# Shifted-patch tokenizer, gated long-convolution mixer and tree feedforward layer

A Trainium2 kernel in raw Bass, and a series of changes to it. Each change is traced through the code, then its result is given.

The kernel works on 128 images, one per partition, in four phases, the first three of which all five engines close together with `leave`. In the first phase 14 bands of 14 patches are transposed into PSUM banks 0 to 3, split into high and low parts by ScalarE and VectorE, multiplied into banks 4 and 5, copied to `praw`, and normalized in `finish`. The second phase takes 50 batches of four tokens through a norm, projections, a short convolution and a gate, and stores the results to scratch memory; the third runs the long convolution in 24 channel groups, and the fourth mixes, adds the residual and applies the tree feedforward. Most working buffers come in pairs indexed by parity. Named semaphores order producers and consumers, with counts that grow by a fixed number per token, band or batch.

## The inputs

The reference program's inputs, by name, type and shape:

~~~text
x: float32 [128, 224, 224, 3]
cls_tok: float32 [1, 1, 192]
L0_tok_gamma: float32 [3840]
L0_tok_beta: float32 [3840]
L0_tok_W: float32 [3840, 192]
L0_tok_b: float32 [192]
L0_attn_w_in: float32 [192, 768]
L0_attn_b_in: float32 [768]
L0_attn_w_filt: float32 [64, 192]
L0_attn_b_filt: float32 [192]
L0_attn_w_short: float32 [192, 1, 3]
L0_attn_b_short: float32 [192]
L0_attn_w_out: float32 [192, 192]
L0_attn_b_out: float32 [192]
L0_ffn_weights_in: float32 [21, 192]
L0_ffn_weights_out: float32 [21, 192]
~~~

## The kernel

This version passes the check below. Parts that the changes do not touch are left out, as marked.

~~~python
import numpy as np
import concourse.bass as bass
from concourse import mybir
F32 = mybir.dt.float32
F32R = mybir.dt.float32r
ALU = mybir.AluOpType
ACT = mybir.ActivationFunctionType
AXIS = mybir.AxisListType
NIMG, IMG, CH, PATCH, DIM = 128, 224, 3, 16, 192
GRID = IMG // PATCH
NTOK = GRID * GRID + 1
QUAD = 4
NBATCH = -(-NTOK // QUAD)
PTOK = NBATCH * QUAD
HALF = DIM // 2
ROWF = IMG * CH
LEAD, PITCH = 4, 680
BAND = PATCH + 2
PXF = PATCH * CH
NFEAT = PATCH * PATCH * 5 * CH
NSHIFT = 5
RINGF = PXF + 2 * CH
PATF = BAND * RINGF
NCHUNK = 8
COPY_POOL = (3, 8, 13)
PATCH_SLOT = [2 if w in COPY_POOL else (w - sum(v < w for v in COPY_POOL)) % 2 for w in range(GRID)]
WCOL = DIM + 2
KROW = NFEAT // 128
HCOL = DIM + 3
SPAD = NTOK // 2
# ... lines 31 to 33 left out
HANK = TAP0 + NTOK
GPADW = 424
CG = 8
NGROUP = DIM // CG
FFREQ = 64
NODES, NODEX = 21, 32
DIMN = DIM + NODEX
INNER = 15
TOK_EPS, LN_EPS = 1e-3, 1e-5
PIXEL_OF = ((0, 0), (0, -1), (0, 1), (-1, 0), (1, 0))
COPY_GAP = 1200
COPY_AT = [s * COPY_GAP + 111 - (di + 1) * RINGF - (dj + 1) * CH for s, (di, dj) in enumerate(PIXEL_OF)]
# ... lines 46 to 57 left out
def build(nc, x, cls_tok, gamma, beta, W, tok_b, w_in, b_in, w_filt, b_filt, w_short, b_short,
          w_out, b_out, wn_in, wn_out, c_basis, c_count, out):
    def dram(name, shape):
        return nc.dram_tensor(name, shape, F32, kind="Internal").ap()
# ... lines 62 to 68 left out
        def __init__(self, start):
            self.at = start
        def take(self, name, shape, dt=F32):
            size = 4 * int(np.prod(shape[1:]))
            t = nc.alloc_sbuf_tensor_at(name, shape, dt, offset=self.at)
            self.at += -(-size // 32) * 32
            return t
# ... lines 76 to 82 left out
    taps = fixed.take("taps", [HALF, 2, 3])
    taps_b = fixed.take("taps_b", [HALF, 2])
    half_neg = fixed.take("half_neg", [128, 16])
    big = fixed.at
    r1 = Region(big)
    band = [r1.take(f"band{s}", [128, BAND, PITCH]) for s in range(2)]
    wf_hi = r1.take("wf_hi", [128, NCHUNK, WCOL], F32R)
    wf_lo = r1.take("wf_lo", [128, NCHUNK, WCOL], F32R)
    xT_hi = [r1.take(f"xT_hi{s}", [128, NCHUNK, 128], F32R) for s in range(2)]
    xT_lo = [r1.take(f"xT_lo{s}", [128, NCHUNK, 128], F32R) for s in range(2)]
    praw = [r1.take(f"praw{s}", [128, GRID, WCOL]) for s in range(2)]
    htile = [r1.take(f"htile{s}", [128, GRID, HCOL]) for s in range(2)]
    prep_end = r1.at
    patch = [r1.take(f"patch{s}", [128, NCHUNK * 128]) for s in range(3)]
# ... lines 97 to 135 left out
    hin = [r2.take(f"hin{s}", [128, QUAD, HCOL]) for s in range(2)]
    xn = [r2.take(f"xn{s}", [128, QUAD, DIM]) for s in range(2)]
    xnT = [r2.take(f"xnT{s}", [HALF, 2, QUAD + 2, 128]) for s in range(2)]
    xn_hi = [r2.take(f"xn_hi{s}", [HALF + 1, 2, QUAD * 128], F32R) for s in range(2)]
    xn_lo = [r2.take(f"xn_lo{s}", [HALF + 1, 2, QUAD * 128], F32R) for s in range(2)]
    silu = [r2.take(f"silu{p}", [128, 2, DIM]) for p in range(2)]
    szv = [r2.take(f"szv{p}", [128, 2, DIMN]) for p in range(2)]
    gate = [r2.take(f"gate{s}", [128, QUAD, DIMN]) for s in range(2)]
    short = [r2.take(f"short{s}", [HALF, 2, QUAD * 128]) for s in range(2)]
    proj = [r2.take(f"proj{s}", [HALF, 2, QUAD, 128]) for s in range(2)]
    woT = zeros[0:HALF, 0:2 * (DIM + 1)].rearrange("p (h k) -> p h k", h=2)
    r3 = Region(big)
    Y = r3.take("Y", [128, PTOK, DIM])
# ... lines 149 to 174 left out
    ps = nc.alloc_psum_tensor("psum", [128, 8, 512], F32)
    S = nc.alloc_semaphore
    BIAS_STEP = 13
# ... lines 178 to 183 left out
    scaled_stored, filter_stored, shifted_loaded = S("scaled_stored"), S("filter_stored"), S("shifted_loaded")
    pads_stored, cls_stored = S("pads_stored"), S("cls_stored")
    band_loaded = [S(f"band_loaded{s}") for s in range(2)]
    ring_zeroed = S("ring_zeroed")
    patch_dve, patch_pool = S("patch_dve"), S("patch_pool")
    xT_in_psum, xT_hi_ready, xT_lo_ready = S("xT_in_psum"), S("xT_hi_ready"), S("xT_lo_ready")
    tok_in_psum, tok_copied = S("tok_in_psum"), S("tok_copied")
    core_squared, edge_squared, edges_summed = S("core_squared"), S("edge_squared"), S("edges_summed")
    tvar_ready, trstd_ready, h_ready, hstat_ready = S("tvar_ready"), S("trstd_ready"), S("h_ready"), S("hstat_ready")
    h_stored = [S(f"h_stored{s}") for s in range(2)]
    h_made, bn_made = S("h_made"), S("bn_made")
    dve_step = S("dve_step")
    pool_step = S("pool_step")
    win_loaded, win_split, win_his, win_nodes = S("win_loaded"), S("win_split"), S("win_his"), S("win_nodes")
    hin_loaded = [S(f"hin_loaded{s}") for s in range(2)]
    xn_ready, xnT_in_psum, xnT_ready, xn_hi_ready, xn_lo_ready = (
        S("xn_ready"), S("xnT_in_psum"), S("xnT_ready"), S("xn_hi_ready"), S("xn_lo_ready"))
    ones_set = S("ones_set")
    halo_ready, centre_ready, short_ready = S("halo_ready"), S("centre_ready"), S("short_ready")
    zv_in_psum, silu_ready, gate_ready = S("zv_in_psum"), S("silu_ready"), S("gate_ready")
    proj_in_psum, proj_ready = S("proj_in_psum"), S("proj_ready")
    gate_stored = [S(f"gate_stored{s}") for s in range(2)]
    short_stored = [S(f"short_stored{s}") for s in range(2)]
    proj_stored = [S(f"proj_stored{s}") for s in range(2)]
    taps_loaded = [S(f"taps_loaded{s}") for s in range(2)]
    conv_in_psum, conv_kept_act, conv_kept_dve, y_padded = (
        S("conv_in_psum"), S("conv_kept_act"), S("conv_kept_dve"), S("y_padded"))
# ... lines 211 to 220 left out
    out_stored = [S(f"out_stored{s}") for s in range(2)]
    def wait(eng, sem, value):
        if not isinstance(value, int) or value > 0:
            eng.wait_ge(sem, value)
    def hold(eng, sem, value):
        if not isinstance(value, int) or value > 0:
            eng.wait_ge(sem, value)
            if not isinstance(value, int):
                eng.sem_inc(carried, 1)
    def leave(eng, n):
        eng.drain().then_inc(phase_left, 1)
        eng.wait_ge(phase_left, 5 * n)
    def bands(eng, tile):
        for hh in range(3):
            tile(hh, hh % 2, hh // 2, hh == 0, False)
        with eng.Fori(0, (GRID - 4) // 2) as j:
            tile(2 * j + 3, 1, j + 1, False, False)
            tile(2 * j + 4, 0, j + 2, False, False)
        tile(GRID - 1, 1, (GRID - 1) // 2, False, True)
    def batches(eng, step, lag, n=NBATCH):
        def peeled(i):
            step(i, i % 2, i // 2, lambda d: 0 <= i - d < n)
        first = 4
        pairs = (n - 1 - first) // 2
        for i in range(first):
            peeled(i)
        with eng.Fori(0, pairs) as j:
            for k in range(2):
                i = first + k
                step(2 * j + i, i % 2, j + i // 2, lambda d: True)
        for i in range(first + 2 * pairs, n + lag):
            peeled(i)
    def prepared(eng):
        eng.wait_ge(prep_dve, 3)
        eng.wait_ge(prep_pool, 3)
        eng.wait_ge(filter_stored, 16)
        eng.wait_ge(cls_stored, 16)
# ... lines 258 to 273 left out
    def rep(row, n):
        return bass.AP(tensor=row.tensor, offset=row.offset, ap=[[0, n]] + [list(a) for a in row.ap])
    with nc.Block() as block:
        @block.sync
        def _(sp):
# ... lines 279 to 357 left out
            leave(sp, 1)
            sp.dma_start(win[0:HALF, :, 0:4 * DIM], w_in.rearrange("(h p) n -> p h n", p=HALF)).then_inc(win_loaded, 16)
            sp.dma_start(win[HALF:HALF + 1, 1, 0:4 * DIM], rep(b_in, 1)).then_inc(win_loaded, 16)
            def load_hin(i, s):
                sp.dma_start(hin[s][:, :, :], h_scr[:, bass.ds(QUAD * i, QUAD), :]).then_inc(hin_loaded[s], 16)
            load_hin(0, 0)
            def step2(i, s, turn, on):
                if on(0) and on(-1):
                    wait(sp, xn_ready, i)
                    load_hin(i + 1, 1 - s)
                if on(1):
                    b, p = i - 1, 1 - s
                    sp.wait_ge(short_ready, 2 * b + 2)
                    sp.dma_start(short_scr[:, :, bass.ds(QUAD * b, QUAD), :].rearrange("p h l b -> p h (l b)"),
                                 short[p][:, :, :]).then_inc(short_stored[p], 16)
                    for hf in range(2):
                        sp.wait_ge(proj_ready, 2 * b + hf + 1)
                        dst = proj_scr[bass.ds(QUAD * b, QUAD), hf * HALF:(hf + 1) * HALF, :]
                        sp.dma_start(dst.rearrange("l d b -> d l b"), proj[p][:, hf, :, :]).then_inc(proj_stored[p], 16)
                    sp.wait_ge(gate_ready, 2 * b + 2)
                    sp.dma_start(gate_scr[:, bass.ds(QUAD * b, QUAD), :], gate[p][:, :, :]).then_inc(gate_stored[p], 16)
            batches(sp, step2, 1)
            for s in range(2):
                n = NBATCH // 2
                sp.wait_ge(short_stored[s], 16 * n)
                sp.wait_ge(proj_stored[s], 32 * n)
                sp.wait_ge(gate_stored[s], 16 * n)
            leave(sp, 2)
            def load_group(g, s):
# ... lines 387 to 399 left out
            def load_gates(i, s):
                sp.dma_start(gy[s][:, :, :], gate_scr[:, bass.ds(QUAD * i, QUAD), :]).then_inc(gy_loaded[s], 16)
                sp.dma_start(sh[s][:, :, :], short_scr[:, :, bass.ds(QUAD * i + 1, QUAD), :].rearrange("p h l b -> p h (l b)"))\
                    .then_inc(gy_loaded[s], 16)
            def load_h(i, s):
                sp.dma_start(hb[s][:, :, :], h_scr[:, bass.ds(QUAD * i, QUAD), :]).then_inc(hb_loaded[s], 16)
            for i in range(2):
                load_gates(i, i)
                load_h(i, i)
            def step4(i, s, turn, on):
                if on(-2):
                    hold(sp, yT_in_psum, 2 * i + 2)
                    hold(sp, u_ready, 2 * i + 2)
                    hold(sp, lgh_ready, i + 1)
                    load_gates(i + 2, s)
                if on(2):
                    b = i - 2
                    hold(sp, out_ready, 2 * b + 2)
                    n = NTOK - QUAD * (NBATCH - 1) if isinstance(b, int) and b == NBATCH - 1 else QUAD
                    sp.dma_start(out[:, bass.ds(QUAD * b, n), :], ob[s][:, 0:n, :]).then_inc(out_stored[s], 16)
                if on(-2):
                    hold(sp, h2_ready, 2 * i + 2)
                    load_h(i + 2, s)
            batches(sp, step4, 2)
            for s in range(2):
                sp.wait_ge(out_stored[s], 16 * NBATCH // 2)
        @block.gpsimd
        def _(pool):
            nc.gpsimd.memset(ident[:, :], 0.0).then_inc(ident_set, 1)
            nc.gpsimd.memset(wf[:, :, :], 0.0).then_inc(prep_pool, 1)
            pool.wait_ge(ident_set, 1)
            nc.gpsimd.affine_select(out=ident[:, :], in_=ident[:, :], compare_op=ALU.not_equal, fill=1.0,
# ... lines 432 to 448 left out
            def rsqrt_h(hh, s):
                hold(pool, h_ready, hh + 1)
                nc.gpsimd.tensor_scalar(hvar[:, :], htile[s][:, :, DIM + 1], LN_EPS, None, ALU.add).then_inc(pool_step, 1)
                pool.wait_ge(pool_step, 2 * hh + 1)
                nc.gpsimd.tensor_tensor(htile[s][:, :, DIM + 1], hvar[:, :], half_neg[:, 0:GRID], ALU.pow).then_inc(pool_step, 1)
# ... lines 454 to 473 left out
            def step2(i, s, turn, on):
                if on(-1):
                    hold(pool, xnT_ready, 2 * i + 2)
                    hold(pool, short_ready, 2 * i)
                    nc.gpsimd.tensor_copy(xnT[1 - s][:, :, 0:2, :], xnT[s][:, :, QUAD:QUAD + 2, :]).then_inc(halo_ready, 1)
# ... lines 479 to 494 left out
            def step4(i, s, turn, on):
                if on(-2):
                    gated(i + 2, s, turn + 2)
                if on(-1):
                    nodes_of_h(i + 1, 1 - s, turn + s + 1)
                if on(0):
                    pool.wait_ge(var_ready, i + 1)
                    nc.gpsimd.tensor_tensor(rstd4[s][:, :], var4[:, :], half_neg[:, 0:QUAD], ALU.pow).then_inc(rstd_ready, 1)
            batches(pool, step4, 0)
        @block.scalar
        def _(act_e):
# ... lines 506 to 508 left out
            def tile(hh, s, turn, first, last):
                act_e.wait_ge(band_loaded[s], 16 * (turn + 1))
                for ww in range(GRID):
# ... lines 512 to 514 left out
                    if not nfirst:
                        act_e.wait_ge(tok_in_psum, n - 1)
                    k = 2 * (ww % 2)
                    nc.scalar.activation(xT_hi[ww % 2][:, :, :].rearrange("p c b -> p (c b)"),
                                         ps[:, k:k + 2, :].rearrange("p k b -> p (k b)"), ACT.Copy).then_inc(xT_hi_ready, 1)
                    if ww == 0 and not first:
                        wait(act_e, tvar_ready, hh - 1)
                    v = LEAD + PXF * ww
                    wait(act_e, core_squared, n)
                    nc.scalar.activation(sq_core, band[s][:, 1:1 + PATCH, v:v + PXF], ACT.Square,
                                         accum_out=core_sum[s][:, ww:ww + 1]).then_inc(core_squared, 1)
                    if ww == 2:
                        wait(act_e, edges_summed, 3 * hh)
                        rows = bass.AP(tensor=band[s][:, :, :].tensor, offset=band[s][:, 0, LEAD:LEAD + 1].offset,
                                       ap=[band[s][:, :, :].ap[0], [PATCH * PITCH, 2], [PITCH, 2], [1, ROWF]])
                        nc.scalar.activation(sq_rows[:, :, :, :], rows, ACT.Square).then_inc(edge_squared, 1)
                        cols = bass.AP(tensor=band[s][:, :, :].tensor, offset=band[s][:, 1, LEAD - CH:LEAD].offset,
                                       ap=[band[s][:, :, :].ap[0], [PXF, GRID + 1], [PITCH, PATCH], [1, 6]])
                        nc.scalar.activation(sq_cols[:, :, :, :], cols, ACT.Square).then_inc(edge_squared, 1)
                    if not (first and ww == 0):
                        copy_token(n - 1, s if ww else 1 - s, (ww - 1) % GRID, hh if ww else hh - 1, first)
                if last:
                    copy_token(GRID * GRID - 1, s, GRID - 1, hh, False)
            def copy_token(n, s, ww, hh, first):
                act_e.wait_ge(tok_in_psum, n + 1)
                if ww == 0 and not first:
                    wait(act_e, h_ready, hh - 1)
                nc.scalar.activation(praw[s][:, ww, :], ps[:, 4 + ww % 2, 0:WCOL], ACT.Copy).then_inc(tok_copied, 1)
            bands(act_e, tile)
            leave(act_e, 1)
            act_e.wait_ge(win_loaded, 32)
            act_e.wait_ge(win_nodes, 2)
            nc.scalar.activation(win_hi[0:HALF, 0, :], win[0:HALF, 0, :], ACT.Copy).then_inc(win_his, 1)
            nc.scalar.activation(win_hi[:, 1, :], win[:, 1, :], ACT.Copy).then_inc(win_his, 1)
            def step2(i, s, turn, on):
                if on(0):
                    for hf in range(2):
                        act_e.wait_ge(xnT_in_psum, 2 * i + hf + 1)
                        if hf == 0 and not (isinstance(i, int) and i < 2):
                            act_e.wait_ge(short_ready, 2 * i - 2)
                            act_e.wait_ge(halo_ready, 5 + i - 1)
                            act_e.wait_ge(xn_lo_ready, 2 * i - 2)
                        nc.scalar.activation(xnT[s][:, hf, 2:2 + QUAD, :], ps[0:HALF, hf, :], ACT.Copy).then_inc(xnT_ready, 1)
                    for hf in range(2):
                        act_e.wait_ge(xnT_ready, 2 * i + hf + 1)
                        if hf == 0:
                            wait(act_e, proj_in_psum, 2 * i - 2)
                            wait(act_e, zv_in_psum, 4 * i - 4)
                        nc.scalar.activation(xn_hi[s][0:HALF, hf, :], xnT[s][:, hf, 2:2 + QUAD, :], ACT.Copy).then_inc(xn_hi_ready, 1)
                    act_e.wait_ge(halo_ready, 5 + i)
                    for hf in range(2):
                        if hf == 0:
                            wait(act_e, short_stored[s], 16 * turn)
                        nc.scalar.activation(short[s][:, hf, :], xnT[s][:, hf, 1:1 + QUAD, :], ACT.Identity,
                                             bias=taps_b[:, hf:hf + 1], scale=taps[:, hf, 1:2]).then_inc(centre_ready, 1)
                if on(1):
                    b, p = i - 1, 1 - s
                    for pr_ in range(2):
                        act_e.wait_ge(zv_in_psum, 4 * b + 2 * pr_ + 1)
                        nc.scalar.activation(silu[pr_][:, :, :], ps[:, 2 + 3 * pr_:4 + 3 * pr_, 0:DIM], ACT.Silu).then_inc(silu_ready, 1)
                        if pr_ == 0:
                            for hf in range(2):
                                act_e.wait_ge(proj_in_psum, 2 * b + hf + 1)
                                if hf == 0:
                                    wait(act_e, proj_stored[p], 32 * (turn - 1 if s == 0 else turn))
                                nc.scalar.activation(proj[p][:, hf, :, :], ps[0:HALF, hf, :], ACT.Copy).then_inc(proj_ready, 1)
            batches(act_e, step2, 1)
            leave(act_e, 2)
            with act_e.Fori(0, NGROUP // 2) as j:
                for s in range(2):
                    g = 2 * j + s
                    act_e.wait_ge(conv_in_psum, 2 * g + 1)
                    v = ps[:, 4 * s:4 * s + 2, 0:2 * NTOK].rearrange("p k (c l) -> p l k c", c=2)[:, ::-1, :, :]
                    dst = Y[:, 0:NTOK, bass.ds(CG * g, 4)].rearrange("p l (k c) -> p l k c", k=2)
                    nc.scalar.activation(dst, v, ACT.Copy).then_inc(conv_kept_act, 1)
            leave(act_e, 3)
            def step4(i, s, turn, on):
                if on(1):
                    b = i - 1
                    act_e.wait_ge(coefT_in_psum, b + 1)
                    wait(act_e, node_in_psum, 2 * b)
                    nc.scalar.activation(coefT[:, :], ps[:, 4, 0:128], ACT.Copy).then_inc(coefT_ready, 1)
                if on(0):
                    act_e.wait_ge(logit_ready, i + 1)
                    act_e.wait_ge(rstd_ready, i + 1)
                    wait(act_e, coef_ready, i)
                    for q in range(QUAD):
                        nc.scalar.activation(gel[:, q, :], logit[:, q, :], ACT.Gelu,
                                             scale=rstd4[s][:, q:q + 1]).then_inc(gel_ready, 1)
            batches(act_e, step4, 1)
        @block.vector
        def _(dve):
            count = [0]
            def own(ins):
                count[0] += 1
                ins.then_inc(dve_step, 1)
                dve.wait_ge(dve_step, count[0])
# ... lines 612 to 641 left out
            for s in range(2, NSHIFT):
                own(nc.vector.tensor_tensor(wf[:, :, 0:DIM], wf[:, :, 0:DIM], w_sh[:, s, :, :], ALU.add))
            for j in range(NCHUNK):
                own(nc.vector.scalar_tensor_tensor(wf[:, j, 0:DIM], csum[:, :], cnt_neg[:, j:j + 1], wf[:, j, 0:DIM],
                                                   ALU.mult, ALU.add))
            own(nc.vector.tensor_copy(wf[:, :, DIM], cnt[:, :]))
            own(nc.vector.tensor_copy(wf_hi[:, :, :], wf[:, :, :]))
            own(nc.vector.tensor_tensor(wf_lo[:, :, :], wf[:, :, :], wf_hi[:, :, :].bitcast(F32), ALU.subtract))
            dve.drain().then_inc(prep_dve, 1)
            chain = count[0]
            CHAIN = 9
            def dve_patch(hh, s, turn, ww):
                if ww == 0:
                    dve.wait_ge(band_loaded[s], 16 * (turn + 1))
                if ww not in COPY_POOL:
                    lay_out(nc.vector, GRID * hh + ww, s, ww).then_inc(patch_dve, 1)
            def tile(hh, s, turn, first, last):
                if first:
                    dve_patch(hh, s, turn, 0)
                for ww in range(GRID):
# ... lines 662 to 667 left out
                    if not (first and ww < 2):
                        dve.wait_ge(tok_in_psum, n - 1)
                    k = 2 * (ww % 2)
                    nc.vector.tensor_tensor(xT_lo[ww % 2][:, :, :].rearrange("p c b -> p (c b)"),
                                            ps[:, k:k + 2, :].rearrange("p k b -> p (k b)"),
                                            xT_hi[ww % 2][:, :, :].rearrange("p c b -> p (c b)").bitcast(F32),
                                            ALU.subtract).then_inc(xT_lo_ready, 1)
                    if ww == 4:
                        edge_sums(hh, s)
                    if not first:
                        finish(hh - 1, 1 - s, ww)
                if last:
                    for ww in range(GRID):
                        finish(hh, s, ww)
            def link(ins, hh, k):
                ins.then_inc(dve_step, 1)
                dve.wait_ge(dve_step, chain + CHAIN * hh + k + 1)
            def edge_sums(hh, s):
                dve.wait_ge(edge_squared, 2 * hh + 2)
                nc.vector.tensor_reduce(row_sum[:, :, :, :], sq_rows[:, :, :, :].rearrange("p a b (w f) -> p a b w f", f=PXF),
                                        AXIS.X, ALU.add).then_inc(edges_summed, 1)
                for side in range(2):
                    nc.vector.tensor_reduce(col_sum[:, side, :], sq_cols[:, :, :, CH * side:CH * side + CH],
                                            AXIS.XY, ALU.add).then_inc(edges_summed, 1)
            def finish(hh, s, ww):
                if ww == 0:
                    dve.wait_ge(core_squared, GRID * hh + GRID)
                    dve.wait_ge(edges_summed, 3 * hh + 3)
                    dve.wait_ge(tok_copied, GRID * hh + GRID)
                    link(nc.vector.tensor_tensor(sum_a[:, :], row_sum[:, 0, 0, :], row_sum[:, 0, 1, :], ALU.subtract), hh, 0)
                    link(nc.vector.tensor_tensor(sum_b[:, :], row_sum[:, 1, 1, :], row_sum[:, 1, 0, :], ALU.subtract), hh, 1)
                    link(nc.vector.tensor_tensor(col_dif[:, :], col_sum[:, 0, :], col_sum[:, 1, :], ALU.subtract), hh, 2)
                    link(nc.vector.tensor_tensor(sum_a[:, :], sum_a[:, :], sum_b[:, :], ALU.add), hh, 3)
                    link(nc.vector.tensor_tensor(sum_b[:, :], col_dif[:, 0:GRID], col_dif[:, 1:GRID + 1], ALU.subtract), hh, 4)
                    link(nc.vector.scalar_tensor_tensor(sum_a[:, :], core_sum[s][:, :], 5.0, sum_a[:, :], ALU.mult, ALU.add), hh, 5)
                    link(nc.vector.tensor_tensor(sum_a[:, :], sum_a[:, :], sum_b[:, :], ALU.add), hh, 6)
                    link(nc.vector.tensor_tensor(musq[:, :], praw[s][:, :, DIM], praw[s][:, :, DIM], ALU.mult), hh, 7)
                    link(nc.vector.scalar_tensor_tensor(sum_a[:, :], sum_a[:, :], 1.0 / NFEAT, musq[:, :], ALU.mult, ALU.subtract), hh, 8)
                    wait(dve, trstd_ready, hh)
                    nc.vector.tensor_scalar(tvar[:, :], sum_a[:, :], 0.0, TOK_EPS, ALU.max, ALU.add).then_inc(tvar_ready, 1)
                end = ww == GRID - 1
                if ww == 2:
                    dve.wait_ge(trstd_ready, hh + 1)
                    if not isinstance(hh, int) or hh >= 2:
                        dve.wait_ge(h_stored[s], 16 * slot_turn(hh, s))
                for w in FINISH[0][ww]:
                    nc.vector.scalar_tensor_tensor(htile[s][:, w, 0:DIM], praw[s][:, w, 0:DIM], trstd[s][:, w:w + 1],
                                                   tok_bias[:, :], ALU.mult, ALU.add).then_inc(h_made, 1)
                for w in FINISH[1][ww]:
                    dve.wait_ge(h_made, GRID * hh + w + 1)
                    nc.vector.bn_stats(bn6[:, w, :], htile[s][:, w, 0:DIM]).then_inc(bn_made, 1)
                if FINISH[2][ww]:
                    hold(dve, bn_made, GRID * hh + FINISH[2][ww][-1] + 1)
                for w in FINISH[2][ww]:
                    ins = nc.vector.bn_aggr(htile[s][:, w, DIM:DIM + 2], bn6[:, w, :])
                if end:
                    ins.then_inc(h_ready, 1)
# ... lines 725 to 728 left out
            FINISH = [[[w for w in range(GRID) if min(first_slice[w] + d, GRID - 1) == ww] for ww in range(GRID)]
# ... lines 730 to 741 left out
            def norm(i, s, turn):
# ... lines 743 to 745 left out
                for q in range(QUAD):
                    ins = nc.vector.tensor_scalar(xn[s][:, q, :], hin[s][:, q, 0:DIM], hin[s][:, q, DIM:DIM + 1],
                                                  hin[s][:, q, DIM + 1:DIM + 2], ALU.subtract, ALU.mult)
                ins.then_inc(xn_ready, 1)
            norm(0, 0, 0)
            steps2 = count[0]
            def step2(i, s, turn, on):
                if on(0):
                    if on(-1):
                        norm(i + 1, 1 - s, turn + (1 if s == 1 else 0))
                    for hf in range(2):
                        dve.wait_ge(xn_hi_ready, 2 * i + hf + 1)
                        if hf == 0:
                            wait(dve, proj_in_psum, 2 * i - 2)
                            wait(dve, zv_in_psum, 4 * i - 4)
                        nc.vector.tensor_tensor(xn_lo[s][0:HALF, hf, :], xnT[s][:, hf, 2:2 + QUAD, :].rearrange("p l b -> p (l b)"),
                                                xn_hi[s][0:HALF, hf, :].bitcast(F32), ALU.subtract).then_inc(xn_lo_ready, 1)
                    for hf in range(2):
                        dve.wait_ge(centre_ready, 2 * i + hf + 1)
                        nc.vector.scalar_tensor_tensor(short[s][:, hf, :], xnT[s][:, hf, 0:QUAD, :].rearrange("p l b -> p (l b)"),
                                                       taps[:, hf, 0:1], short[s][:, hf, :], ALU.mult, ALU.add).then_inc(left_ready, 1)
                    for hf in range(2):
                        dve.wait_ge(left_ready, 2 * i + hf + 1)
                        nc.vector.scalar_tensor_tensor(short[s][:, hf, :], xnT[s][:, hf, 2:2 + QUAD, :].rearrange("p l b -> p (l b)"),
                                                       taps[:, hf, 2:3], short[s][:, hf, :], ALU.mult, ALU.add).then_inc(short_ready, 1)
                if on(1):
                    b, p = i - 1, 1 - s
                    for pr_ in range(2):
                        dve.wait_ge(silu_ready, 2 * b + pr_ + 1)
                        nc.vector.tensor_tensor(szv[pr_][:, :, 0:DIM], ps[:, 2 + 3 * pr_:4 + 3 * pr_, DIM:2 * DIM],
                                                silu[pr_][:, :, :], ALU.mult).then_inc(szv_ready, 1)
                        dve.wait_ge(szv_ready, 2 * b + pr_ + 1)
                        dve.wait_ge(zv_in_psum, 4 * b + 2 * pr_ + 2)
                        if pr_ == 0:
                            wait(dve, gate_stored[p], 16 * (turn - 1 if s == 0 else turn))
                        nc.vector.tensor_tensor(gate[p][:, 2 * pr_:2 * pr_ + 2, :],
                                                ps[:, 4 + 3 * pr_, 0:2 * DIMN].rearrange("p (l d) -> p l d", l=2),
                                                szv[pr_][:, :, :], ALU.mult).then_inc(gate_ready, 1)
            left_ready, szv_ready = S("left_ready"), S("szv_ready")
            for p in range(2):
                nc.vector.memset(szv[p][:, :, DIM:], 1.0).then_inc(ones_set, 1)
            dve.wait_ge(ones_set, 2)
            batches(dve, step2, 1)
            leave(dve, 2)
            dve.wait_ge(wo_turned, 1)
            nc.vector.tensor_copy(woT[:, :, :], ps[0:HALF, 0:2, 0:DIM + 1]).then_inc(wo_copied, 1)
            dve.wait_ge(wo_turned, 2)
            nc.vector.tensor_copy(w_out_sb[0:HALF, 0, DIM:DIMN], ps[0:HALF, 2, 0:NODEX]).then_inc(wo_nodes, 1)
            nc.vector.tensor_copy(w_out_sb[:, 1, DIM:DIMN], ps[0:HALF + 1, 3, 0:NODEX]).then_inc(wo_nodes, 1)
            with dve.Fori(0, NGROUP // 2) as j:
                for s in range(2):
# ... lines 797 to 808 left out
            def add_short(i, s, loads):
                dve.wait_ge(gy_loaded[s], 32 * loads)
                for hf in range(2):
                    dve.wait_ge(yT_in_psum, 2 * i + hf + 1)
                    if hf == 0:
                        wait(dve, mix_in_psum, 2 * i - 2)
                    nc.vector.tensor_tensor(uT[s][0:HALF, hf, :], ps[0:HALF, hf, :], sh[s][:, hf, :], ALU.add)\
                        .then_inc(u_ready, 1)
            def add_h(b, s, k):
                dve.wait_ge(node_in_psum, 2 * b + k + 1)
# ... lines 819 to 821 left out
            VISITS = 6
# ... lines 823 to 853 left out
            def step4(i, s, turn, on):
                if on(-1):
                    add_short(i + 1, 1 - s, turn + s + 1)
                def between(k):
                    if on(2):
                        if k == 0:
                            wait(dve, out_stored[s], 16 * (turn - 1))
                        add_h(i - 2, s, k)
                if on(1):
                    coefficients(i - 1, between)
                else:
                    between(0)
                    between(1)
                if on(0):
                    dve.wait_ge(hb_loaded[s], 16 * (turn + 1))
                    for k in range(2):
                        dve.wait_ge(mix_in_psum, 2 * i + k + 1)
                        if k == 0:
                            wait(dve, out_ready, 2 * i - 2)
                        nc.vector.tensor_tensor(h2[s][:, 2 * k:2 * k + 2, :],
                                                ps[:, 2 + k, 0:2 * DIMN].rearrange("p (l d) -> p l d", l=2)[:, :, 0:DIM],
                                                hb[s][:, 2 * k:2 * k + 2, 0:DIM], ALU.add).then_inc(h2_ready, 1)
                    dve.wait_ge(lgh_ready, i + 1)
                    wait(dve, gel_ready, QUAD * i)
                    nc.vector.tensor_tensor(logit[:, :, :].rearrange("p (k l) n -> p k l n", k=2),
                                            ps[:, 2:4, 0:2 * DIMN].rearrange("p k (l d) -> p k l d", l=2)[:, :, :, DIM:DIMN],
                                            lgh[s][:, :, :].rearrange("p (k l) n -> p k l n", k=2), ALU.add).then_inc(logit_ready, 1)
                    dve.wait_ge(h2_ready, 2 * i + 2)
                    for q in range(QUAD):
                        ins = nc.vector.bn_stats(bn4[:, q, :], h2[s][:, q, :])
                    ins.then_inc(stat_step, 1)
                    walk(i, 0)
                    walk(i, 1)
                    hold(dve, stat_step, 2 * i + 1)
                    for q in range(QUAD):
                        ins = nc.vector.bn_aggr(mv4[:, q, :], bn4[:, q, :])
                    ins.then_inc(stat_step, 1)
                    walk(i, 2)
                    dve.wait_ge(stat_step, 2 * i + 2)
                    wait(dve, rstd_ready, i)
                    nc.vector.tensor_scalar(var4[:, :], mv4[:, :, 1], LN_EPS, None, ALU.add).then_inc(var_ready, 1)
                    for k in range(3, VISITS):
                        walk(i, k)
            batches(dve, step4, 2)
        @block.tensor
        def _(pe):
# ... lines 900 to 914 left out
            pe.wait_ge(dve_step, BIAS_STEP)
            nc.tensor.matmul(ps[:, 6, 0:DIM], ones[0:1, :], bias_row[:, :], start=True, stop=True).then_inc(prep_pe, 1)
            def transposes(n, s, ww, hh, first):
                own = GRID - len(COPY_POOL)
                if ww in COPY_POOL:
                    pe.wait_ge(patch_pool, len(COPY_POOL) * hh + COPY_POOL.index(ww) + 1)
                else:
                    pe.wait_ge(patch_dve, own * hh + ww - sum(v < ww for v in COPY_POOL) + 1)
                if not (first and ww < 2):
                    pe.wait_ge(xT_lo_ready, n - 1)
                for c in range(NCHUNK):
                    last = nc.tensor.transpose(ps[:, 2 * (ww % 2) + c // 4, 128 * (c % 4):128 * (c % 4) + 128],
                                               patch[PATCH_SLOT[ww]][:, 128 * c:128 * c + 128], ident[:, :])
                last.then_inc(xT_in_psum, 1)
            def products(n, w, first):
                o = ps[:, 4 + w % 2, 0:WCOL]
                if not (first and w < 2):
                    pe.wait_ge(tok_copied, n - 1)
                hi, lo = xT_hi[w % 2], xT_lo[w % 2]
                pe.wait_ge(xT_hi_ready, n + 1)
                for c in range(NCHUNK):
                    nc.tensor.matmul(o, hi[:, c, :], wf_hi[:, c, :], start=(c == 0), stop=False)
                    nc.tensor.matmul(o, hi[:, c, :], wf_lo[:, c, :], start=False, stop=False)
                pe.wait_ge(xT_lo_ready, n + 1)
                for c in range(NCHUNK):
                    last = nc.tensor.matmul(o, lo[:, c, :], wf_hi[:, c, :], start=False, stop=(c == NCHUNK - 1))
                last.then_inc(tok_in_psum, 1)
            prepared(pe)
            def tile(hh, s, turn, first, last_band):
                for ww in range(GRID):
                    n = GRID * hh + ww
                    transposes(n, s, ww, hh, first)
# ... lines 947 to 954 left out
            K = (HALF, HALF + 1)
            def split3(o, lhs, rhs, hf_list=(0, 1)):
                for hf in hf_list:
                    (ah, al), (bh, bl) = lhs(hf), rhs(hf)
                    nc.tensor.matmul(o, ah, bh, start=(hf == 0), stop=False)
                    nc.tensor.matmul(o, ah, bl, start=False, stop=False)
                    last = nc.tensor.matmul(o, al, bh, start=False, stop=(hf == 1))
                return last
            def step2(i, s, turn, on):
                if on(0):
                    pe.wait_ge(xn_ready, i + 1)
                    for hf in range(2):
                        if isinstance(i, int) and i == 1:
                            pe.wait_ge(xnT_ready, hf + 1)
                        elif not isinstance(i, int) or i >= 2:
                            pe.wait_ge(proj_ready, 2 * (i - 2) + hf + 1)
                        for q in range(QUAD):
                            last = nc.tensor.transpose(ps[0:HALF, hf, 128 * q:128 * q + 128],
                                                       xn[s][:, q, hf * HALF:(hf + 1) * HALF], ident[:, :])
                        last.then_inc(xnT_in_psum, 1)
                if on(1):
                    b, p = i - 1, 1 - s
                    def tok(q):
                        return lambda hf: (xn_hi[p][0:K[hf], hf, 128 * q:128 * q + 128], xn_lo[p][0:K[hf], hf, 128 * q:128 * q + 128])
                    pe.wait_ge(xn_hi_ready, 2 * b + 2)
                    pe.wait_ge(xn_lo_ready, 2 * b + 2)
                    for pr_ in range(2):
                        if not isinstance(b, int) or b >= 1:
                            pe.wait_ge(gate_ready, 2 * (b - 1) + pr_ + 1)
                        for q in range(2):
                            last = split3(ps[:, 2 + 3 * pr_ + q, 0:2 * DIM], tok(2 * pr_ + q),
                                          lambda hf: (win_hi[0:K[hf], hf, DIM:3 * DIM], win_lo[0:K[hf], hf, DIM:3 * DIM]))
                        last.then_inc(zv_in_psum, 1)
                        for q in range(2):
                            last = split3(ps[:, 4 + 3 * pr_, DIMN * q:DIMN * (q + 1)], tok(2 * pr_ + q),
                                          lambda hf: (win_hi[0:K[hf], hf, 3 * DIM:], win_lo[0:K[hf], hf, 3 * DIM:]))
                        last.then_inc(zv_in_psum, 1)
                        if pr_ == 0:
                            for mh in range(2):
                                if on(0):
                                    pe.wait_ge(xnT_ready, 2 * i + mh + 1)
                                else:
                                    pe.wait_ge(proj_ready, 2 * b - 1 + mh)
                                last = split3(ps[0:HALF, mh, :],
                                              lambda hf: (win_hi[0:K[hf], hf, mh * HALF:(mh + 1) * HALF],
                                                          win_lo[0:K[hf], hf, mh * HALF:(mh + 1) * HALF]),
                                              lambda hf: (xn_hi[p][0:K[hf], hf, :], xn_lo[p][0:K[hf], hf, :]))
                                last.then_inc(proj_in_psum, 1)
            batches(pe, step2, 1)
            leave(pe, 2)
# ... lines 1005 to 1045 left out
            def step4(i, s, turn, on):
                if on(-1):
                    turn_y(i + 1, 1 - s)
                if on(2):
                    b = i - 2
                    pe.wait_ge(coefT_ready, b + 1)
                    wait(pe, out_ready, 2 * b)
                    for k in range(2):
                        nc.tensor.matmul(ps[:, 6 + k, 0:2 * DIM], coefT[:, :],
                                         node_out[:, 2 * k:2 * k + 2, :].rearrange("p l d -> p (l d)"), start=True, stop=True)\
                            .then_inc(node_in_psum, 1)
                if on(0):
                    pe.wait_ge(u_ready, 2 * i + 2)
                    wait(pe, logit_ready, i)
                    for k in range(2):
                        for q in range(2):
                            for hf in range(2):
                                kk = K[hf]
                                last = nc.tensor.matmul(ps[:, 2 + k, DIMN * q:DIMN * (q + 1)],
                                                        uT[s][0:kk, hf, 128 * (2 * k + q):128 * (2 * k + q) + 128],
                                                        w_out_sb[0:kk, hf, :], start=(hf == 0), stop=(hf == 1))
                        last.then_inc(mix_in_psum, 1)
                if on(1):
                    pe.wait_ge(coef_ready, i)
                    nc.tensor.transpose(ps[:, 4, 0:128], coef[:, :, :].rearrange("p q n -> p (q n)"), ident[:, :])\
                        .then_inc(coefT_in_psum, 1)
            batches(pe, step4, 2)
NAMES = ["x", "cls_tok", "L0_tok_gamma", "L0_tok_beta", "L0_tok_W", "L0_tok_b", "L0_attn_w_in", "L0_attn_b_in",
         "L0_attn_w_filt", "L0_attn_b_filt", "L0_attn_w_short", "L0_attn_b_short", "L0_attn_w_out", "L0_attn_b_out",
         "L0_ffn_weights_in", "L0_ffn_weights_out"]
def kernel(**inputs):
# ... lines 1077 to 1081 left out
    args = [nc.dram_tensor(f"in_{n}", a.shape, F32, kind="ExternalInput").ap() for n, a in arrays.items()]
    result = nc.dram_tensor("out_0", (NIMG, NTOK, DIM), F32, kind="ExternalOutput").ap()
# ... lines 1084 to 1087 left out
~~~

## The check

Each version is built for the chip and then run in the instruction-level simulator with its race detector on. The run must end, and the outputs must be finite and agree with the reference within bounds. A version can fail by a data race (a PSUM bank conflict among them), a semaphore race, a deadlock, NaN or inf, wrong values, a read of memory that it has not written, or a refusal by the build. The simulator fills memory that was never written with NaN and refuses most reads of bytes that still belong to an earlier tile.

## Change 1, to the kernel above

~~~diff
--- before.py
+++ after.py
@@ -361,10 +361,11 @@
             def load_hin(i, s):
                 sp.dma_start(hin[s][:, :, :], h_scr[:, bass.ds(QUAD * i, QUAD), :]).then_inc(hin_loaded[s], 16)
             load_hin(0, 0)
+            load_hin(1, 1)
             def step2(i, s, turn, on):
-                if on(0) and on(-1):
-                    wait(sp, xn_ready, i)
-                    load_hin(i + 1, 1 - s)
+                if on(-2):
+                    hold(sp, xn_ready, i + 1)
+                    load_hin(i + 2, s)
                 if on(1):
                     b, p = i - 1, 1 - s
                     sp.wait_ge(short_ready, 2 * b + 2)
@@ -523,6 +524,8 @@
                     wait(act_e, core_squared, n)
                     nc.scalar.activation(sq_core, band[s][:, 1:1 + PATCH, v:v + PXF], ACT.Square,
                                          accum_out=core_sum[s][:, ww:ww + 1]).then_inc(core_squared, 1)
+                    if not (first and ww == 0):
+                        copy_token(n - 1, s if ww else 1 - s, (ww - 1) % GRID, hh if ww else hh - 1, first)
                     if ww == 2:
                         wait(act_e, edges_summed, 3 * hh)
                         rows = bass.AP(tensor=band[s][:, :, :].tensor, offset=band[s][:, 0, LEAD:LEAD + 1].offset,
~~~

The change loads `hin` two batches ahead instead of one and adds a call of `copy_token` right after the `sq_core` activation in the scalar engine's `tile`. Two things are to be checked: whether `load_hin(i + 2, s)` overwrites `hin[s]` only after `norm` has read it, and whether the counts of `tok_copied` at which `products` and `finish` wait stand for the copies they depend on.

`norm` reads `hin[s]` in four `tensor_scalar` instructions, and the last carries `ins.then_inc(xn_ready, 1)`, so one increment stands for one batch. `hold(sp, xn_ready, i + 1)` waits for batch `i` and then refills the slot that batch `i` used. Batches 0 and 1 are loaded in front, and steps 0 to 47 load 2 to 49. This place holds.

`copy_token` now stands twice in each step of `tile`: after the `sq_core` activation and, unchanged, at the step's end. In the first band at `ww == 1` both calls write the 194 elements of `praw[0][:, 0, :]`. The second waits only for `tok_in_psum` at 1, which the first already passed. Nothing on ScalarE waits for the first write in between, whereas `wait(act_e, core_squared, n)` guards each rewrite of `sq_core`. Two unordered writes of one buffer are a data race.

Both carry the same values, so that overlap alone would not harm a chip. The doubled count would: `finish` waits for `tok_copied` at 14, now reached after seven tokens. That comes no earlier than the second band.

Verdict: it fails with a data race.

Result: the version failed with a data race.

~~~text
RaceCondition: Single-core race (core 0)
WRITE(praw0_65) without proper synchronization with prior op WRITE(praw0_65) which is Activation instruction #21, but this WRITE is only synchronized with Activation instructions through #18.
Prior Instruction I-1085 : ACT Activation wait:S[tok_in_psum]>=1 out=[dt.float32@praw0_65_set:[[2716, 128], [1, 194]]] in=[dt.float32@psum_set+2048:[[4096, 128], [1, 194]], 0, 1, 0] func=ActivationFunctionType.Copy  update:S[tok_copied]++1
Current Instruction I-1087 : ACT Activation wait:S[tok_in_psum]>=1 out=[dt.float32@praw0_65_set:[[2716, 128], [1, 194]]] in=[dt.float32@psum_set+2048:[[4096, 128], [1, 194]], 0, 1, 0] func=ActivationFunctionType.Copy  update:S[tok_copied]++1
~~~

## Change 2, to the kernel above

~~~diff
--- before.py
+++ after.py
@@ -139,7 +139,7 @@
     xn_hi = [r2.take(f"xn_hi{s}", [HALF + 1, 2, QUAD * 128], F32R) for s in range(2)]
     xn_lo = [r2.take(f"xn_lo{s}", [HALF + 1, 2, QUAD * 128], F32R) for s in range(2)]
     silu = [r2.take(f"silu{p}", [128, 2, DIM]) for p in range(2)]
-    szv = [r2.take(f"szv{p}", [128, 2, DIMN]) for p in range(2)]
+    szv = [r2.take(f"szv{p}", [128, 2, DIM]) for p in range(2)]
     gate = [r2.take(f"gate{s}", [128, QUAD, DIMN]) for s in range(2)]
     short = [r2.take(f"short{s}", [HALF, 2, QUAD * 128]) for s in range(2)]
     proj = [r2.take(f"proj{s}", [HALF, 2, QUAD, 128]) for s in range(2)]
@@ -198,10 +198,9 @@
     hin_loaded = [S(f"hin_loaded{s}") for s in range(2)]
     xn_ready, xnT_in_psum, xnT_ready, xn_hi_ready, xn_lo_ready = (
         S("xn_ready"), S("xnT_in_psum"), S("xnT_ready"), S("xn_hi_ready"), S("xn_lo_ready"))
-    ones_set = S("ones_set")
     halo_ready, centre_ready, short_ready = S("halo_ready"), S("centre_ready"), S("short_ready")
     zv_in_psum, silu_ready, gate_ready = S("zv_in_psum"), S("silu_ready"), S("gate_ready")
-    proj_in_psum, proj_ready = S("proj_in_psum"), S("proj_ready")
+    proj_in_psum, proj_ready, node_kept = S("proj_in_psum"), S("proj_ready"), S("node_kept")
     gate_stored = [S(f"gate_stored{s}") for s in range(2)]
     short_stored = [S(f"short_stored{s}") for s in range(2)]
     proj_stored = [S(f"proj_stored{s}") for s in range(2)]
@@ -375,6 +374,7 @@
                         dst = proj_scr[bass.ds(QUAD * b, QUAD), hf * HALF:(hf + 1) * HALF, :]
                         sp.dma_start(dst.rearrange("l d b -> d l b"), proj[p][:, hf, :, :]).then_inc(proj_stored[p], 16)
                     sp.wait_ge(gate_ready, 2 * b + 2)
+                    sp.wait_ge(node_kept, 2 * b + 2)
                     sp.dma_start(gate_scr[:, bass.ds(QUAD * b, QUAD), :], gate[p][:, :, :]).then_inc(gate_stored[p], 16)
             batches(sp, step2, 1)
             for s in range(2):
@@ -408,17 +408,17 @@
                 load_h(i, i)
             def step4(i, s, turn, on):
                 if on(-2):
-                    hold(sp, yT_in_psum, 2 * i + 2)
-                    hold(sp, u_ready, 2 * i + 2)
-                    hold(sp, lgh_ready, i + 1)
+                    sp.wait_ge(yT_in_psum, 2 * i + 2)
+                    sp.wait_ge(u_ready, 2 * i + 2)
+                    sp.wait_ge(lgh_ready, i + 1)
                     load_gates(i + 2, s)
                 if on(2):
                     b = i - 2
-                    hold(sp, out_ready, 2 * b + 2)
+                    sp.wait_ge(out_ready, 2 * b + 2)
                     n = NTOK - QUAD * (NBATCH - 1) if isinstance(b, int) and b == NBATCH - 1 else QUAD
                     sp.dma_start(out[:, bass.ds(QUAD * b, n), :], ob[s][:, 0:n, :]).then_inc(out_stored[s], 16)
                 if on(-2):
-                    hold(sp, h2_ready, 2 * i + 2)
+                    sp.wait_ge(h2_ready, 2 * i + 2)
                     load_h(i + 2, s)
             batches(sp, step4, 2)
             for s in range(2):
@@ -578,6 +578,13 @@
                                 if hf == 0:
                                     wait(act_e, proj_stored[p], 32 * (turn - 1 if s == 0 else turn))
                                 nc.scalar.activation(proj[p][:, hf, :, :], ps[0:HALF, hf, :], ACT.Copy).then_inc(proj_ready, 1)
+                    for pr_ in range(2):
+                        act_e.wait_ge(zv_in_psum, 4 * b + 2 * pr_ + 2)
+                        if pr_ == 0:
+                            wait(act_e, gate_stored[p], 16 * (turn - 1 if s == 0 else turn))
+                        nc.scalar.activation(gate[p][:, 2 * pr_:2 * pr_ + 2, DIM:DIMN],
+                                             ps[:, 4 + 3 * pr_, 0:2 * DIMN].rearrange("p (l d) -> p l d", l=2)[:, :, DIM:DIMN],
+                                             ACT.Copy).then_inc(node_kept, 1)
             batches(act_e, step2, 1)
             leave(act_e, 2)
             with act_e.Fori(0, NGROUP // 2) as j:
@@ -772,19 +779,16 @@
                     b, p = i - 1, 1 - s
                     for pr_ in range(2):
                         dve.wait_ge(silu_ready, 2 * b + pr_ + 1)
-                        nc.vector.tensor_tensor(szv[pr_][:, :, 0:DIM], ps[:, 2 + 3 * pr_:4 + 3 * pr_, DIM:2 * DIM],
+                        nc.vector.tensor_tensor(szv[pr_][:, :, :], ps[:, 2 + 3 * pr_:4 + 3 * pr_, DIM:2 * DIM],
                                                 silu[pr_][:, :, :], ALU.mult).then_inc(szv_ready, 1)
                         dve.wait_ge(szv_ready, 2 * b + pr_ + 1)
                         dve.wait_ge(zv_in_psum, 4 * b + 2 * pr_ + 2)
                         if pr_ == 0:
                             wait(dve, gate_stored[p], 16 * (turn - 1 if s == 0 else turn))
-                        nc.vector.tensor_tensor(gate[p][:, 2 * pr_:2 * pr_ + 2, :],
-                                                ps[:, 4 + 3 * pr_, 0:2 * DIMN].rearrange("p (l d) -> p l d", l=2),
+                        nc.vector.tensor_tensor(gate[p][:, 2 * pr_:2 * pr_ + 2, 0:DIM],
+                                                ps[:, 4 + 3 * pr_, 0:2 * DIMN].rearrange("p (l d) -> p l d", l=2)[:, :, 0:DIM],
                                                 szv[pr_][:, :, :], ALU.mult).then_inc(gate_ready, 1)
             left_ready, szv_ready = S("left_ready"), S("szv_ready")
-            for p in range(2):
-                nc.vector.memset(szv[p][:, :, DIM:], 1.0).then_inc(ones_set, 1)
-            dve.wait_ge(ones_set, 2)
             batches(dve, step2, 1)
             leave(dve, 2)
             dve.wait_ge(wo_turned, 1)
@@ -981,6 +985,7 @@
                     for pr_ in range(2):
                         if not isinstance(b, int) or b >= 1:
                             pe.wait_ge(gate_ready, 2 * (b - 1) + pr_ + 1)
+                            pe.wait_ge(node_kept, 2 * (b - 1) + pr_ + 1)
                         for q in range(2):
                             last = split3(ps[:, 2 + 3 * pr_ + q, 0:2 * DIM], tok(2 * pr_ + q),
                                           lambda hf: (win_hi[0:K[hf], hf, DIM:3 * DIM], win_lo[0:K[hf], hf, DIM:3 * DIM]))
~~~

The change has ScalarE copy the node columns of `gate` under `node_kept`, narrows `szv` to `DIM`, and turns the `hold` calls in the sync engine's `step4` into plain waits. Two things are to be checked: whether `node_kept` and `gate_ready` order both writes of `gate[p]` and both PSUM reads against store and refill, and whether `step4`'s waits take effect without the `carried` increments.

VectorE writes columns `0:DIM` of `gate[p]` and ScalarE columns `DIM:DIMN`, each with one increment per `pr_`. The store waits for both counts at `2 * b + 2`, both writers wait for `gate_stored[p]`, and the tensor engine waits for both counts before it refills a bank. Store and refill are ordered.

In `step4` each replaced `hold` began with `eng.wait_ge(sem, value)` at the same value, and its increment of `carried` came after that wait. The waits still precede their DMAs.

What remains is the two PSUM reads against each other. In batch 0 with `pr_` 0, the gate product and the node copy both read bank 4 on all 128 partitions, and both need `zv_in_psum` at 2. VectorE's last wait on ScalarE is `silu_ready` at 1, raised before the node copy; the node copy waits for nothing that the gate product raises. They can read bank 4 together. The PSUM page of the Trainium skill makes that a collision, reads and disjoint columns included, which the hardware does not arbitrate.

Verdict: it fails with a data race.

Result: the version failed with a data race.

~~~text
PsumBankConflict: PSUM bank conflict (core 0): Activation READ(psum) and the earlier DVE READ(psum) both use PSUM bank 4, partitions 0-31, and nothing orders them: the earlier instruction is DVE instruction #1187 and engine Activation is only synchronized with DVE instructions through #1171. Two engines may not access one 2048-byte PSUM bank within the same 32-partition quadrant at the same time, reads included and whether or not their bytes overlap (here partitions 0-127 on DVE and 0-127 on Activation): the bank is one single-ported RAM per partition and the hardware does not arbitrate. On trn2 the NEFF runs to completion and NRT reports TRAINIUM_NC_ERROR_TYPE_PSUM_COLLISION (NRT_EXEC_COMPLETED_WITH_ERR, code 1004), a colliding read can return corrupted data and a colliding Activation or DVE write is mostly dropped; measured for every pairing of a PE write, an Activation read or write and a DVE read or write in one block, clean across quadrants and across banks. Order the two with a semaphore wait, or put them on different banks. (neuron-cc's scheduler fences such pairs, in a pass concourse does not run; Tile serializes the accesses to each PSUM bank.)
[cut]
~~~

## Change 3, to the kernel above

~~~diff
--- before.py
+++ after.py
@@ -86,8 +86,8 @@
     big = fixed.at
     r1 = Region(big)
     band = [r1.take(f"band{s}", [128, BAND, PITCH]) for s in range(2)]
-    wf_hi = r1.take("wf_hi", [128, NCHUNK, WCOL], F32R)
-    wf_lo = r1.take("wf_lo", [128, NCHUNK, WCOL], F32R)
+    wf_parts = r1.take("wf_parts", [128, NCHUNK, 2 * WCOL], F32R)
+    wf_hi, wf_lo = wf_parts[:, :, 0:WCOL], wf_parts[:, :, WCOL:]
     xT_hi = [r1.take(f"xT_hi{s}", [128, NCHUNK, 128], F32R) for s in range(2)]
     xT_lo = [r1.take(f"xT_lo{s}", [128, NCHUNK, 128], F32R) for s in range(2)]
     praw = [r1.take(f"praw{s}", [128, GRID, WCOL]) for s in range(2)]
~~~

The change allocates `wf_hi` and `wf_lo` as one buffer, `wf_parts`, and makes the two names views of its left and right column halves. Two things are to be checked: whether every later slice and `bitcast` of `wf_hi` and `wf_lo` is valid on a view and reaches the intended elements, and whether `wf_parts` leaves the buffers taken after it in `r1` at suitable addresses.

The printed uses of the two names are slices: `wf_hi[:, :, :]`, `wf_lo[:, :, :]`, `wf_hi[:, c, :]` and `wf_lo[:, c, :]`. A chunk's row in `wf_parts` has 388 elements, with `wf_hi` at 0 to 193 and `wf_lo` at 194 to 387. A slice of the view for chunk `c` is therefore 194 contiguous elements from `388 * c` or `388 * c + 194`, and the two never overlap. The full slices keep the shape [128, 8, 194]; only the step between chunks grows from 194 to 388, inside the partition. `bitcast(F32)` goes from one 4-byte type to another and keeps steps and counts. `wf_lo` starts 776 bytes in, a multiple of 4.

`take` rounds a size up to 32 bytes. Each old buffer took 4 · 8 · 194 = 6208 bytes, exactly 194 · 32, and the pair 12416. `wf_parts` takes 4 · 8 · 388 = 12416, so `xT_hi` and all buffers after it keep their addresses.

`own` still waits between the copy into `wf_hi` and the subtraction that reads it.

Verdict: it passes the check.

Result: the version passed the check.

## Change 4, on top of change 3

~~~diff
--- before.py
+++ after.py
@@ -187,7 +187,7 @@
     ring_zeroed = S("ring_zeroed")
     patch_dve, patch_pool = S("patch_dve"), S("patch_pool")
     xT_in_psum, xT_hi_ready, xT_lo_ready = S("xT_in_psum"), S("xT_hi_ready"), S("xT_lo_ready")
-    tok_in_psum, tok_copied = S("tok_in_psum"), S("tok_copied")
+    tok_in_psum, tok_copied, tok_summed = S("tok_in_psum"), S("tok_copied"), S("tok_summed")
     core_squared, edge_squared, edges_summed = S("core_squared"), S("edge_squared"), S("edges_summed")
     tvar_ready, trstd_ready, h_ready, hstat_ready = S("tvar_ready"), S("trstd_ready"), S("h_ready"), S("hstat_ready")
     h_stored = [S(f"h_stored{s}") for s in range(2)]
@@ -361,10 +361,11 @@
             def load_hin(i, s):
                 sp.dma_start(hin[s][:, :, :], h_scr[:, bass.ds(QUAD * i, QUAD), :]).then_inc(hin_loaded[s], 16)
             load_hin(0, 0)
+            load_hin(1, 1)
             def step2(i, s, turn, on):
-                if on(0) and on(-1):
-                    wait(sp, xn_ready, i)
-                    load_hin(i + 1, 1 - s)
+                if on(-2):
+                    hold(sp, xn_ready, i + 1)
+                    load_hin(i + 2, s)
                 if on(1):
                     b, p = i - 1, 1 - s
                     sp.wait_ge(short_ready, 2 * b + 2)
@@ -523,6 +524,8 @@
                     wait(act_e, core_squared, n)
                     nc.scalar.activation(sq_core, band[s][:, 1:1 + PATCH, v:v + PXF], ACT.Square,
                                          accum_out=core_sum[s][:, ww:ww + 1]).then_inc(core_squared, 1)
+                    if not (first and ww == 0):
+                        copy_token(n - 1, s if ww else 1 - s, (ww - 1) % GRID, hh if ww else hh - 1, first)
                     if ww == 2:
                         wait(act_e, edges_summed, 3 * hh)
                         rows = bass.AP(tensor=band[s][:, :, :].tensor, offset=band[s][:, 0, LEAD:LEAD + 1].offset,
@@ -531,15 +534,13 @@
                         cols = bass.AP(tensor=band[s][:, :, :].tensor, offset=band[s][:, 1, LEAD - CH:LEAD].offset,
                                        ap=[band[s][:, :, :].ap[0], [PXF, GRID + 1], [PITCH, PATCH], [1, 6]])
                         nc.scalar.activation(sq_cols[:, :, :, :], cols, ACT.Square).then_inc(edge_squared, 1)
-                    if not (first and ww == 0):
-                        copy_token(n - 1, s if ww else 1 - s, (ww - 1) % GRID, hh if ww else hh - 1, first)
                 if last:
                     copy_token(GRID * GRID - 1, s, GRID - 1, hh, False)
             def copy_token(n, s, ww, hh, first):
                 act_e.wait_ge(tok_in_psum, n + 1)
                 if ww == 0 and not first:
                     wait(act_e, h_ready, hh - 1)
-                nc.scalar.activation(praw[s][:, ww, :], ps[:, 4 + ww % 2, 0:WCOL], ACT.Copy).then_inc(tok_copied, 1)
+                nc.scalar.activation(praw[s][:, ww, :], ps[:, 4 + ww % 2, WCOL:2 * WCOL], ACT.Copy).then_inc(tok_copied, 1)
             bands(act_e, tile)
             leave(act_e, 1)
             act_e.wait_ge(win_loaded, 32)
@@ -645,8 +646,8 @@
                 own(nc.vector.scalar_tensor_tensor(wf[:, j, 0:DIM], csum[:, :], cnt_neg[:, j:j + 1], wf[:, j, 0:DIM],
                                                    ALU.mult, ALU.add))
             own(nc.vector.tensor_copy(wf[:, :, DIM], cnt[:, :]))
-            own(nc.vector.tensor_copy(wf_hi[:, :, :], wf[:, :, :]))
-            own(nc.vector.tensor_tensor(wf_lo[:, :, :], wf[:, :, :], wf_hi[:, :, :].bitcast(F32), ALU.subtract))
+            own(nc.vector.tensor_copy(wf_hi, wf[:, :, :]))
+            own(nc.vector.tensor_tensor(wf_lo, wf[:, :, :], wf_hi.bitcast(F32), ALU.subtract))
             dve.drain().then_inc(prep_dve, 1)
             chain = count[0]
             CHAIN = 9
@@ -672,13 +673,19 @@
                                             ps[:, k:k + 2, :].rearrange("p k b -> p (k b)"),
                                             xT_hi[ww % 2][:, :, :].rearrange("p c b -> p (c b)").bitcast(F32),
                                             ALU.subtract).then_inc(xT_lo_ready, 1)
+                    if not (first and ww == 0):
+                        sum_token(n - 1, s if ww else 1 - s, (ww - 1) % GRID, hh if ww else hh - 1, first)
                     if ww == 4:
                         edge_sums(hh, s)
                     if not first:
                         finish(hh - 1, 1 - s, ww)
                 if last:
+                    sum_token(GRID * GRID - 1, s, GRID - 1, hh, False)
                     for ww in range(GRID):
                         finish(hh, s, ww)
+            def sum_token(n, s, ww, hh, first):
+                dve.wait_ge(tok_copied, n + 1)
+                nc.vector.tensor_tensor(praw[s][:, ww, :], ps[:, 4 + ww % 2, 0:WCOL], praw[s][:, ww, :], ALU.add).then_inc(tok_summed, 1)
             def link(ins, hh, k):
                 ins.then_inc(dve_step, 1)
                 dve.wait_ge(dve_step, chain + CHAIN * hh + k + 1)
@@ -693,7 +700,7 @@
                 if ww == 0:
                     dve.wait_ge(core_squared, GRID * hh + GRID)
                     dve.wait_ge(edges_summed, 3 * hh + 3)
-                    dve.wait_ge(tok_copied, GRID * hh + GRID)
+                    dve.wait_ge(tok_summed, GRID * hh + GRID)
                     link(nc.vector.tensor_tensor(sum_a[:, :], row_sum[:, 0, 0, :], row_sum[:, 0, 1, :], ALU.subtract), hh, 0)
                     link(nc.vector.tensor_tensor(sum_b[:, :], row_sum[:, 1, 1, :], row_sum[:, 1, 0, :], ALU.subtract), hh, 1)
                     link(nc.vector.tensor_tensor(col_dif[:, :], col_sum[:, 0, :], col_sum[:, 1, :], ALU.subtract), hh, 2)
~~~

The change loads `hin` two batches ahead, moves `copy_token` earlier and points it at PSUM columns `WCOL:2 * WCOL`, and adds `sum_token`, which adds columns `0:WCOL` into `praw`. Two things are to be checked: whether `products` writes every PSUM column that `copy_token` reads, and whether the wait in `products` keeps each bank intact until `sum_token` has read it.

In `products` every matmul writes `o = ps[:, 4 + w % 2, 0:WCOL]`, columns 0 to 193 of bank 4 or 5, and all three partial products accumulate there. The transposes go to banks 0 to 3 and the bias product to bank 6. `copy_token` now reads `WCOL:2 * WCOL`, columns 194 to 387. At `ww == 1` of the first band it waits for `tok_in_psum` at 1, raised by the last matmul of token 0, and reads those columns of bank 4. That product put nothing in them, so the first copy reads unwritten PSUM. On a chip, `sum_token` would add stale data to a sum already complete.

`products` for token `n` refills the bank of token `n - 2` after `pe.wait_ge(tok_copied, n - 1)`. `sum_token` for token `n - 2` waits for the same count before it reads that bank, so that wait does not hold the refill back until the read is done. This second fault needs token 2's product, which waits for the increment that token 0's copy carries. The unwritten read is met first.

Verdict: it reads memory that it has not written, or goes out of bounds.

Result: the version read memory that it had not written, or went out of bounds.

~~~text
RuntimeError: Attempt to read data for psum tensor psum (id: 1) accessed memory that's uninitialized
~~~
